# A change to a kernel

A Trainium2 kernel in raw Bass. Each change is traced through the code before it is run; then its result is given, and at the end why.

## The inputs

From the reference program:

~~~python
kernel_name = 'mk_flamingo_gated_d1_seqx_r4_45ca6b'
~~~

The reference program's inputs, by name, type and shape:

~~~text
x: float32 [4, 512, 512]
ctx_512: float32 [4, 64, 128]
g_xattn: float32 [1]
g_ffn: float32 [1]
L0_xattn_Wq: float32 [2048, 512]
L0_xattn_w_kc_q: float32 [16, 128, 384]
L0_xattn_w_kc_kv: float32 [16, 128, 128]
L0_xattn_W_qr: float32 [16, 384, 64]
L0_xattn_W_kr: float32 [16, 128, 64]
L0_xattn_Wo: float32 [512, 2048]
L0_ffn_wq_gate: int32 [1408, 512]
L0_ffn_s_gate: float32 [1408]
L0_ffn_wq_up: int32 [1408, 512]
L0_ffn_s_up: float32 [1408]
L0_ffn_wq_down: int32 [512, 1408]
L0_ffn_s_down: float32 [512]
~~~

## The kernel

This version passes the check below. Parts that the changes do not touch are left out, as marked.

~~~python
import concourse.bass as bass
from concourse import mybir
from contextlib import ExitStack
FP32 = mybir.dt.float32
FP16 = mybir.dt.float16
INT32 = mybir.dt.int32
ALU = mybir.AluOpType
ACT = mybir.ActivationFunctionType
AX = mybir.AxisListType
RMAX = bass.bass_isa.ReduceOp.max
P = 128
B, S, D = 4, 512, 512
H, L = 16, 64
DK = 128
DC = 128
CQ = 384
R = 64
HID = 1408
DCH = D // P
QCH = CQ // P
JCH = HID // P
TPB = S // P
NT = B * TPB
PAIRS = H // 2
BL = B * L
HL = H * L
EPS = 1e-5
ZERO_POINT = 128.0
X_SCALE = 256.0
P_SCALE = 4096.0
TOP = 32768.0
EXACT = 2048.0
TINY = 1e-30
DOWN_J = (3, 3, 3, 2)
PIECES = 3 * 4
# ... lines 36 to 38 left out
def piece_width(n):
    return HID if n < 8 else DOWN_J[n - 8] * D
def t2_at(h):
    return (h // 4) * 4 + (h % 2) * 2 + (h // 2) % 2
def gated_block(nc, x_d, ctx_d, ctx_swapped_d, cos_d, sin_d, gx_d, gf_d, wq_d, wkcq_d, wkckv_d,
                wqr_d, wkr_d, wo_d, wg_d, wu_d, wd_d, sg_d, su_d, sd_d, out_d):
    ctx = ExitStack()
    with ctx:
        def sb(name, shape, dt):
            return ctx.enter_context(nc.sbuf_tensor(name, shape, dt))
        def sem(name):
            return ctx.enter_context(nc.semaphore(name))
        g_region = sb("g_region", [P, 2 * DCH * B * HL], FP16)
        v_region = sb("v_region", [P, PAIRS * 2 * B * D], FP16)
        x_res = sb("x_res", [P, NT, D], FP32)
        work = sb("work", [P, 8192], FP32)
        ident = sb("ident", [P, P], FP32)
        kvt = sb("kvt", [P, BL], FP32)
        down_row = sb("down_row", [P, D], FP32)
        sg = sb("sg", [P, JCH], FP32)
        su = sb("su", [P, JCH], FP32)
# ... lines 60 to 65 stand in the diff
        ln_bias = sb("ln_bias", [P, NT], FP32)
        newton = sb("newton", [P, 3, TPB], FP32)
        spare = sb("spare", [P, TPB * D], FP32)
        row_max = sb("row_max", [P, 2, H], FP32)
        row_sum = sb("row_sum", [P, 2, H], FP32)
        row_inv = sb("row_inv", [P, 2, H], FP32)
        part_max = sb("part_max", [P, 20], FP32)
# ... lines 73 to 78 stand in the diff
        v_all = v_region[:, :].rearrange("p (q s b n) -> p q s b n", q=PAIRS, s=2, b=B)
        g32 = g_region[:, :].bitcast(FP32)
        at = 0
# ... lines 82 to 87 left out
        wkckv = g32[:, at:at + H * DK]
        at += H * DK
        ctx_t = g32[:, at:at + BL]
# ... lines 91 to 96 stand in the diff
        t2 = work[:, 0:H * BL]
        ex = [work[:, i * HL:(i + 1) * HL] for i in range(2)]
        x2t = work[:, 2048:4096].bitcast(FP16).rearrange("p (s c t) -> p s c t", s=2, c=DCH)
        u_t = work[:, 4096:8192]
        a1t = work[:, 4096:4096 + PAIRS * DK].rearrange("p (q k) -> p q k", q=PAIRS)
        pt = work[:, 4096:6144].bitcast(FP16).rearrange("p (i s q t) -> p i s q t", i=2, s=2, q=PAIRS)
        xn = [work[:, 6144 + i * D:6144 + (i + 1) * D] for i in range(2)]
        xt = work[:, 7168:8192].bitcast(FP16).rearrange("p (i s c t) -> p i s c t", i=2, s=2, c=DCH)
# ... lines 105 to 110 stand in the diff
            return g_region[:, k * B * HL:k * B * HL + HOLE]
        def w_hi(n):
# ... lines 113 to 118 stand in the diff
        widest = HOLE // 2
        h_all = v_region[:, PIECES * widest:PIECES * widest + 2 * JCH * S] \
            .rearrange("p (s j t) -> p s j t", s=2, j=JCH)
        w_tmp = v_region[:, PIECES * widest + 2 * JCH * S:PIECES * widest + 2 * JCH * S + 2 * widest].bitcast(FP32)
        ffn_src = [wg_d[:, c, :] for c in range(DCH)] + [wu_d[:, c, :] for c in range(DCH)]
        ffn_src += [wd_d[:, sum(DOWN_J[:k]) * D:sum(DOWN_J[:k + 1]) * D] for k in range(4)]
        psum = ctx.enter_context(nc.psum_tensor("psum", [P, 4096], FP32))
        def slot(n):
            return psum[:, (n % 4) * 1024:(n % 4 + 1) * 1024]
# ... lines 128 to 130 left out
        out_ps = psum[:, 3072:3584]
        xt_ps = psum[:, 3584:4096]
        def gate_ps(j):
# ... lines 134 to 144 stand in the diff
            return sc[:, i:i + 1]
        w_scale = sc[:, 20:23]
        w_inv = sc[:, 23:26]
# ... lines 148 to 151 left out
        keys_loaded = [sem(f"keys_loaded{g}") for g in range(4)]
        wkckv_loaded = sem("wkckv_loaded")
        wq_loaded = [sem(f"wq_loaded{g}") for g in range(4)]
# ... lines 155 to 161 stand in the diff
        rope_step = sem("rope_step")
        kv_ready = sem("kv_ready")
        kr_filled = sem("kr_filled")
        kr_copied = sem("kr_copied")
        a1_filled = sem("a1_filled")
        a1_copied = sem("a1_copied")
# ... lines 168 to 172 left out
        g_hi_ready = sem("g_hi_ready")
        g_lo_ready = sem("g_lo_ready")
        v_filled = sem("v_filled")
# ... lines 176 to 181 stand in the diff
        g_scales_ready = sem("g_scales_ready")
        v_scales_ready = sem("v_scales_ready")
        ffn_scales_ready = sem("ffn_scales_ready")
        big_ready = sem("big_ready")
        tanh_ready = sem("tanh_ready")
        stats_ready = sem("stats_ready")
        meanvar_ready = sem("meanvar_ready")
        x1_stats_ready = sem("x1_stats_ready")
        x1_meanvar_ready = sem("x1_meanvar_ready")
        ln_step = sem("ln_step")
        ln_ready = sem("ln_ready")
# ... lines 193 to 196 left out
        scores_ready = sem("scores_ready")
        row_max_ready = sem("row_max_ready")
        shifted_ready = sem("shifted_ready")
# ... lines 200 to 208 left out
        piece_maxed = sem("piece_maxed")
        piece_cast = sem("piece_cast")
# ... lines 211 to 213 left out
        xn2_ready = sem("xn2_ready")
        x2t_filled = sem("x2t_filled")
        x2t_hi_ready = sem("x2t_hi_ready")
        x2t_lo_ready = sem("x2t_lo_ready")
        gate_filled = sem("gate_filled")
        up_filled = sem("up_filled")
        silu_ready = sem("silu_ready")
        hidden_ready = sem("hidden_ready")
# ... lines 222 to 225 left out
        out_ready = sem("out_ready")
        SLOT_U = PAIRS // 4
        SLOT_V = SLOT_U + H // 4
# ... lines 229 to 237 stand in the diff
            return x_res[:, bass.ds(t, 1), :].rearrange("p a n -> p (a n)")
        block = ctx.enter_context(nc.Block())
        @block.sync
        def _(sp):
            sp.dma_start(ctx_t, ctx_d).then_inc(ctx_loaded, 16)
            sp.dma_start(ctx_s, ctx_swapped_d).then_inc(ctx_loaded, 16)
            sp.dma_start(cos_t, cos_d).then_inc(ctx_loaded, 16)
            sp.dma_start(sin_t, sin_d).then_inc(ctx_loaded, 16)
            sp.dma_start(wkr, wkr_d).then_inc(wkr_loaded, 16)
            sp.dma_start(wkckv, wkckv_d).then_inc(wkckv_loaded, 16)
            for g in range(4):
                sp.dma_start(wo[:, 4 * g:4 * g + 4], wo_d[:, 4 * g:4 * g + 4]).then_inc(wo_loaded[g], 16)
            sp.dma_start(gx[:, :], gx_d.partition_broadcast(P)).then_inc(params_loaded, 16)
            sp.dma_start(gf[:, :], gf_d.partition_broadcast(P)).then_inc(params_loaded, 16)
            sp.dma_start(sg[:, :], sg_d).then_inc(params_loaded, 16)
            sp.dma_start(su[:, :], su_d).then_inc(params_loaded, 16)
            sp.dma_start(down_row[:, :], sd_d.partition_broadcast(P)).then_inc(params_loaded, 16)
            for g in range(4):
                sp.dma_start(wqr[:, 4 * g:4 * g + 4], wqr_d[:, 4 * g:4 * g + 4]).then_inc(keys_loaded[g], 16)
                sp.dma_start(wkcq[:, 4 * g:4 * g + 4], wkcq_d[:, 4 * g:4 * g + 4]).then_inc(keys_loaded[g], 16)
            for g in range(4):
                sp.dma_start(wq[:, 4 * g:4 * g + 4], wq_d[:, 4 * g:4 * g + 4]).then_inc(wq_loaded[g], 16)
            sp.wait_ge(g_scales_ready, 1)
# ... lines 261 to 272 stand in the diff
                sp.wait_ge(piece_cast, PIECES)
                sp.wait_ge(piece_maxed, PIECES)
# ... lines 275 to 281 stand in the diff
                    sp.dma_start(out_d[:, bass.ds(b * TPB + i, 1), :], o_sb[i].rearrange("p (a n) -> p a n", a=1)) \
                        .then_inc(out_stored[i], 16)
            for i in range(TPB):
                sp.wait_ge(out_stored[i], 16 * (B + 1))
        @block.gpsimd
        def _(pool):
# ... lines 288 to 299 left out
                    .then_inc(probs_ready, 1)
            with pool.Fori(0, B - 1) as g:
                for k in range(TPB):
# ... lines 303 to 309 stand in the diff
                        probabilities((B - 1) * TPB + k, k % 2)
            pool.wait_ge(tensor_max, 6)
            nc.gpsimd.partition_all_reduce(all_max[:, 4:8], tens_max[:, 4:8], P, RMAX).then_inc(max_shared, 1)
            pool.wait_ge(big_ready, 1)
            again = pool.value_load(big[0:1, 0:1], min_val=0, max_val=1)
            with pool.If(again != 0):
                pool.wait_ge(attn_ready, NT)
# ... lines 317 to 326 stand in the diff
                    pool.wait_ge(piece_scaled, n + 1)
                    nc.gpsimd.tensor_tensor(w_lo(n), w_tmp[:, 0:w], w_hi(n), ALU.subtract).then_inc(piece_split, 1)
            with pool.Fori(0, B) as b:
                for i in range(TPB):
                    pool.wait_ge(down_scaled, b * TPB + i + 1)
# ... lines 332 to 350 stand in the diff
            for k in range(4):
                act.wait_ge(t2_filled, k + 1)
                nc.scalar.activation(t2[:, k * 1024:(k + 1) * 1024], slot(SLOT_T2 + k), ACT.Copy) \
                    .then_inc(t2_copied, 1)
            def normalise(dst, t):
                return nc.scalar.activation(dst, x_tile(t), ACT.Identity, scale=ln_scale[:, bass.ds(t, 1)],
                                            bias=ln_bias[:, bass.ds(t, 1)])
            act.wait_ge(g_scales_ready, 1)
            for h in range(H):
                act.wait_ge(g_filled, h + 1)
                nc.scalar.activation(g_all[:, 0, :, :, h * L:(h + 1) * L].rearrange("p c b l -> p (c b) l"),
                                     slot(SLOT_G + h).rearrange("p (m l) -> p m l", l=L),
                                     ACT.Copy, scale=s1("g_up")).then_inc(g_hi_ready, 1)
# ... lines 364 to 369 left out
            def attention_period(i, k, scores, probs):
                if scores:
                    act.wait_ge(xt_filled, i + 2)
                    nc.scalar.activation(xt[:, (k + 1) % 2, 0].rearrange("p c t -> p (c t)"), xt_ps, ACT.Copy) \
                        .then_inc(xt_hi_ready, 1)
                if probs:
                    act.wait_ge(pt_filled, i)
                    nc.scalar.activation(pt[:, (k + 1) % 2, 0].rearrange("p q t -> p (q t)"), pt_ps, ACT.Copy,
                                         scale=P_SCALE).then_inc(pt_hi_ready, 1)
                if scores:
                    act.wait_ge(shifted_ready, i + 1)
                    nc.scalar.activation(ex[k % 2], ex[k % 2], ACT.Exp, scale=s1("exp_scale")) \
                        .then_inc(exp_ready, 1)
                    normalise(xn[k % 2], (i + 2) % NT).then_inc(xn_ready, 1)
            for k in range(TPB):
                if k == 2:
# ... lines 386 to 404 stand in the diff
            with act.Fori(0, B) as b:
                for j in range(JCH):
                    act.wait_ge(gate_filled, b * JCH + j + 1)
                    nc.scalar.activation(sil[j % 2], gate_ps(j), ACT.Silu, scale=sg[:, j:j + 1]) \
                        .then_inc(silu_ready, 1)
                    act.wait_ge(hidden_ready, b * JCH + j + 1)
                    nc.scalar.activation(h_all[:, 0, j, :], hid[j % 2], ACT.Copy).then_inc(h_hi_ready, 1)
                    if j in (1, 3, 5, 7):
                        i = j // 2
                        normalise(xn2[i], (b * TPB + TPB + i) % NT).then_inc(xn2_ready, 1)
                first_parts_of_x2t(b + 1, x2t_ps)
        @block.vector
        def _(dve):
# ... lines 418 to 420 left out
            nc.vector.tensor_tensor(by_batch(kvt[:, :]), by_batch(ctx_t),
                                    cos_t.unsqueeze(1).to_broadcast([P, B, L]), ALU.mult).then_inc(rope_step, 1)
            nc.vector.tensor_tensor(by_batch(ctx_s), by_batch(ctx_s),
                                    sin_t.unsqueeze(1).to_broadcast([P, B, L]), ALU.mult).then_inc(rope_step, 1)
            dve.wait_ge(rope_step, 2)
            nc.vector.tensor_tensor(kvt[:, :], kvt[:, :], ctx_s, ALU.add).then_inc(kv_ready, 1)
            maxed = [0]
            def max_of(src):
                nc.vector.tensor_reduce(part_max[:, maxed[0]:maxed[0] + 1], src, AX.X, ALU.max,
                                        apply_absolute_value=True).then_inc(piece_max, 1)
                maxed[0] += 1
            def max_of_four(k):
                dve.wait_ge(piece_max, maxed[0])
                nc.vector.tensor_reduce(tens_max[:, k:k + 1], part_max[:, 4 * k:4 * k + 4], AX.X, ALU.max) \
                    .then_inc(tensor_max, 1)
            steps = [0]
            def step(instruction):
# ... lines 438 to 496 stand in the diff
                var = meanvar[:, :, 1:2].rearrange("p t a -> p (t a)")
                done = [0]
                def after(instruction):
                    instruction.then_inc(ln_step, 1)
                    done[0] += 1
                    dve.wait_ge(ln_step, call * LN_STEPS + done[0])
                after(nc.vector.tensor_scalar(v, var, EPS, None, ALU.add))
                after(nc.vector.tensor_scalar(y.bitcast(INT32), v.bitcast(INT32), 1, None, ALU.logical_shift_right))
                after(nc.vector.tensor_scalar(y.bitcast(INT32), y.bitcast(INT32), -1.0, float(0x5F3759DF),
                                              ALU.mult, ALU.add))
                for _ in range(NEWTONS):
                    after(nc.vector.tensor_tensor(c, y, y, ALU.mult))
                    after(nc.vector.tensor_tensor(c, c, v, ALU.mult))
                    after(nc.vector.tensor_scalar(c, c, -0.5, 1.5, ALU.mult, ALU.add))
                    after(nc.vector.tensor_tensor(y, y, c, ALU.mult))
                after(nc.vector.tensor_scalar(scale, y, X_SCALE, None, ALU.mult))
                nc.vector.scalar_tensor_tensor(out=bias, in0=mean, scalar=-1.0, in1=scale,
# ... lines 514 to 525 stand in the diff
                    out=g_all[:, 1, :, :, h * L:(h + 1) * L].rearrange("p c b l -> p (c b) l"),
# ... lines 527 to 534 stand in the diff
                m = k % 2
                if scores:
                    dve.wait_ge(scores_ready, i + 1)
                    nc.vector.tensor_reduce(row_max[:, m, :], by_head(scores_ps(k)), AX.X, ALU.max) \
                        .then_inc(row_max_ready, 1)
                    dve.wait_ge(row_max_ready, i + 1)
                    nc.vector.tensor_tensor(by_head(ex[m]), by_head(scores_ps(k)),
                                            row_max[:, m, :].unsqueeze(2).to_broadcast([P, H, L]),
                                            ALU.subtract).then_inc(shifted_ready, 1)
                    dve.wait_ge(xt_hi_ready, i + 2)
                    nc.vector.tensor_tensor(xt[:, (k + 1) % 2, 1].rearrange("p c t -> p (c t)"), xt_ps,
                                            xt[:, (k + 1) % 2, 0].rearrange("p c t -> p (c t)"),
                                            ALU.subtract).then_inc(xt_lo_ready, 1)
                if probs:
                    dve.wait_ge(pt_hi_ready, i)
                    nc.vector.scalar_tensor_tensor(out=pt[:, (k + 1) % 2, 1].rearrange("p q t -> p (q t)"),
                                                   in0=pt_ps, scalar=P_SCALE,
                                                   in1=pt[:, (k + 1) % 2, 0].rearrange("p q t -> p (q t)"),
                                                   op0=ALU.mult, op1=ALU.subtract).then_inc(pt_lo_ready, 1)
                if scores:
                    dve.wait_ge(exp_ready, i + 1)
                    nc.vector.tensor_reduce(row_sum[:, m, :], by_head(ex[m]), AX.X, ALU.add) \
                        .then_inc(row_sum_ready, 1)
                    dve.wait_ge(row_sum_ready, i + 1)
                    nc.vector.reciprocal(row_inv[:, m, :], row_sum[:, m, :]).then_inc(row_inv_ready, 1)
                if attn:
                    dve.wait_ge(attn_ready, i - 1)
                    nc.vector.scalar_tensor_tensor(out=x_tile(i - 2), in0=out_ps, scalar=s1("attn_gain"),
                                                   in1=x_tile(i - 2), op0=ALU.mult, op1=ALU.add) \
# ... lines 564 to 579 stand in the diff
            nc.vector.tensor_tensor(xt[:, 0, 1].rearrange("p c t -> p (c t)"), xt_ps,
                                    xt[:, 0, 0].rearrange("p c t -> p (c t)"), ALU.subtract) \
# ... lines 582 to 590 stand in the diff
                    if k == 1:
                        batch_normalisation(g)
            for k in range(TPB):
# ... lines 594 to 598 left out
            def second_parts_of_x2t(b, ps):
                for i in range(TPB):
                    dve.wait_ge(x2t_hi_ready, b * TPB + i + 1)
                    nc.vector.tensor_tensor(x2t[:, 1, :, i * P:(i + 1) * P],
# ... lines 603 to 609 stand in the diff
                                    apply_absolute_value=True).then_inc(tensor_max, 1)
            dve.wait_ge(piece_maxed, PIECES)
            nc.vector.tensor_reduce(tens_max[:, 4:7], ffn_max[:, :].rearrange("p (m n) -> p m n", m=3),
                                    AX.X, ALU.max).then_inc(tensor_max, 1)
            dve.wait_ge(max_shared, 3)
            step(nc.vector.tensor_scalar(w_big, all_max[:, 4:7], EXACT - ZERO_POINT, None, ALU.is_gt))
            step(nc.vector.tensor_reduce(s1("t0"), w_big, AX.X, ALU.max))
            nc.vector.tensor_copy(big[:, :], s1("t0")).then_inc(big_ready, 1)
# ... lines 618 to 623 left out
            step(nc.vector.tensor_tensor(s1("t0"), w_bound[:, 0:1], w_bound[:, 1:2], ALU.mult))
            step(nc.vector.tensor_tensor(s1("t0"), s1("t0"), all_max[:, 7:8], ALU.mult))
# ... lines 626 to 656 left out
        def _(pe):
            pe.wait_ge(wkr_loaded, 16)
            pe.wait_ge(kv_ready, 1)
            for q in range(PAIRS):
                last = nc.tensor.matmul(psum[:, q * BL:(q + 1) * BL], wkr[:, q * P:(q + 1) * P], kvt[:, :],
                                        start=True, stop=True)
                if q % 4 == 3:
                    last.then_inc(kr_filled, 1)
            pe.wait_ge(wkckv_loaded, 16)
            for h in range(H):
                if h in (8, 12):
                    pe.wait_ge(kr_copied, h // 4 - 1)
                last = nc.tensor.matmul(slot(SLOT_U + h // 4)[:, (h % 4) * BL:(h % 4 + 1) * BL],
                                        wkckv[:, h * DK:(h + 1) * DK], kvt[:, :], start=True, stop=True)
# ... lines 671 to 689 stand in the diff
                for c in range(QCH):
                    for h in (2 * q, 2 * q + 1):
                        half = (h % 2) * R
                        last = nc.tensor.matmul(slot(SLOT_A1)[half:half + R, q * DK:(q + 1) * DK],
                                                wqr[:, h, c, :], wkcq[:, h, c, :],
                                                start=c == 0, stop=c == QCH - 1)
                if q % 4 == 3:
                    last.then_inc(a1_filled, 1)
# ... lines 698 to 705 stand in the diff
                                        krt[half:half + R, h // 2, :], start=True, stop=True)
                if h % 4 == 3:
                    last.then_inc(t2_filled, 1)
            for h in range(H):
                if h % 4 == 0:
                    pe.wait_ge(wq_loaded[h // 4], 16)
# ... lines 712 to 715 left out
                for c in range(DCH):
                    last = nc.tensor.matmul(slot(SLOT_G + h)[:, c * BL:(c + 1) * BL], wq[:, h, c * P:(c + 1) * P],
                                            t2[:, t2_at(h) * BL:(t2_at(h) + 1) * BL], start=True, stop=True)
                last.then_inc(g_filled, 1)
            def transpose_rows(dst, src):
                for c in range(DCH):
                    last = nc.tensor.transpose(dst[:, c * P:(c + 1) * P], src[:, c * P:(c + 1) * P], ident[:, :])
# ... lines 723 to 727 left out
            def attention_period(i, k, b, scores, probs, attn):
                if scores:
                    pe.wait_ge(xt_lo_ready, i + 1)
                    if not isinstance(i, int) or i >= 2:
                        pe.wait_ge(shifted_ready, i - 1)
                    m = k % 2
                    for c in range(DCH):
                        for sx, sy in ((0, 0), (0, 1), (1, 0)):
                            for n in range(HL // 512):
                                last = nc.tensor.matmul(scores_ps(k)[:, n * 512:(n + 1) * 512], xt[:, m, sx, c, :],
                                                        g_at(sy, c, b, n), start=c == 0 and sx + sy == 0,
                                                        stop=c == DCH - 1 and sx == 1)
                    last.then_inc(scores_ready, 1)
                    pe.wait_ge(xn_ready, i + 2)
                    transpose_rows(xt_ps, xn[(k + 1) % 2]).then_inc(xt_filled, 1)
                if probs:
                    pe.wait_ge(probs_ready, i)
                    if not isinstance(i, int) or i >= 2:
                        pe.wait_ge(pt_lo_ready, i - 1)
                    for q in range(PAIRS):
                        last = nc.tensor.transpose(pt_ps[:, q * P:(q + 1) * P],
                                                   ex[(k + 1) % 2][:, q * P:(q + 1) * P], ident[:, :])
                    last.then_inc(pt_filled, 1)
                if attn:
                    pe.wait_ge(pt_lo_ready, i - 1)
                    if not isinstance(i, int) or i >= 3:
                        pe.wait_ge(x1_ready, i - 2)
                    bb = b if k % TPB >= 2 else b - 1
                    for q in range(PAIRS):
                        for sx, sy in ((0, 0), (0, 1), (1, 0)):
                            last = nc.tensor.matmul(out_ps, pt[:, k % 2, sx, q, :], v_at(q, sy, bb),
                                                    start=q == 0 and sx + sy == 0,
                                                    stop=q == PAIRS - 1 and sx == 1)
                    last.then_inc(attn_ready, 1)
            pe.wait_ge(ident_ready, 1)
            pe.wait_ge(xn_ready, 1)
            pe.wait_ge(g_lo_ready, H - 3)
            transpose_rows(xt_ps, xn[0]).then_inc(xt_filled, 1)
            pe.wait_ge(g_lo_ready, H)
            for k in range(TPB):
                attention_period(k, k, 0, True, k >= 1, k >= 2)
            with pe.Fori(1, B) as g:
                for k in range(TPB):
                    attention_period(g * TPB + k, k, g, True, True, True)
# ... lines 772 to 781 stand in the diff
                    pe.wait_ge(x2t_lo_ready, b * TPB + TPB)
                    for j in range(JCH):
                        for first, ps, filled, freed in ((0, gate_ps(j), gate_filled, silu_ready),
                                                         (DCH, up_ps(j), up_filled, hidden_ready)):
                            if j >= 2:
                                pe.wait_ge(freed, b * JCH + j - 1)
                            for c in range(DCH):
                                for sx, w in parts:
                                    last = nc.tensor.matmul(ps, w(first + c)[:, j * P:(j + 1) * P], x2t[:, sx, c, :],
# ... lines 791 to 796 stand in the diff
                        if i >= 2:
                            pe.wait_ge(down_scaled, b * TPB + i - 1)
                        for j in range(JCH):
                            n, m = down_piece(j)
                            if i == 0 and j == JCH - 1:
                                pe.wait_ge(h_lo_ready, b * JCH + JCH)
                            for sx, w in parts:
                                last = nc.tensor.matmul(down_ps(i), h_all[:, sx, j, i * P:(i + 1) * P],
                                                        w(8 + n)[:, m * D:(m + 1) * D],
# ... lines 806 to 816 stand in the diff
            pe.wait_ge(big_ready, 1)
            general = pe.value_load(big[0:1, 0:1], min_val=0, max_val=1)
            with pe.If(general != 0):
                pe.wait_ge(piece_split, PIECES)
# ... lines 821 to 871 left out
~~~

## The check

Each version is built for the chip and then run in the instruction-level simulator with its race detector on. The run must end, and the outputs must be finite and agree with the reference within bounds. A version can fail by a data race, a semaphore race, a deadlock, NaN or inf, wrong values, a read of memory that it has not written, or a refusal by the build. The simulator fills memory that was never written with NaN and refuses most reads of bytes that still belong to an earlier tile. The race detector takes semaphore waits and drains, with what follows from them, as order. Queue order serves between TensorE's matmuls and transposes, except in the row-tile case below; on another engine it does not order a compute instruction's write after an earlier compute instruction's read, whatever the distance. It also counts as data races, when nothing orders them, two engines on one PSUM bank and 32-partition quadrant, reads included; two matmuls from different row tiles of one tiling mode into one bank and quadrant; and two Pool instructions in which different Q7 cores both read or both write the same 16 partitions, the cores being counted from each operand's start partition. A wait on an engine's compute instruction covers its earlier compute instructions. Most reads of SBUF or PSUM bytes last written under another tensor's name are refused, padding included.

## Change 1, to the kernel above

~~~diff
--- before.py
+++ after.py
@@ -60,6 +60,8 @@
         sgsu = sb("sgsu", [P, JCH], FP32)
         gx = sb("gx", [P, 1], FP32)
         gf = sb("gf", [P, 1], FP32)
+        x_stats = sb("x_stats", [P, TPB, 6], FP32)
+        x_meanvar = sb("x_meanvar", [P, TPB, 2], FP32)
         stats = sb("stats", [P, TPB, 6], FP32)
         meanvar = sb("meanvar", [P, TPB, 2], FP32)
         ln_scale = sb("ln_scale", [P, NT], FP32)
@@ -73,6 +75,7 @@
         tens_max = sb("tens_max", [P, 8], FP32)
         all_max = sb("all_max", [P, 8], FP32)
         ffn_max = sb("ffn_max", [P, PIECES], FP32)
+        part_sum = sb("part_sum", [P, 8], FP32)
         sc = sb("sc", [P, 32], FP32)
         big = sb("big", [P, 1], INT32)
         g_all = g_region[:, :].rearrange("p (s c b n) -> p s c b n", s=2, c=DCH, b=B)
@@ -91,6 +94,7 @@
         ctx_s = g32[:, at + BL:at + 2 * BL]
         cos_t = g32[:, at + 2 * BL:at + 2 * BL + L]
         sin_t = g32[:, at + 2 * BL + L:at + 2 * BL + 2 * L]
+        at_end = at + 2 * BL + 2 * L
         v32 = v_region[:, :].bitcast(FP32)
         wq = x_res
         wo = v32[:, H * D:2 * H * D].rearrange("p (h n) -> p h n", h=H)
@@ -105,6 +109,7 @@
         sil = [work[:, 4096 + i * S:4096 + (i + 1) * S] for i in range(2)]
         hid = [work[:, 5120 + i * S:5120 + (i + 1) * S] for i in range(2)]
         o_sb = [work[:, 6144 + i * D:6144 + (i + 1) * D] for i in range(TPB)]
+        junk = g_region[:, 2 * at_end:2 * at_end + 4 * D]
         krt = spare[:, :].rearrange("p (q n) -> p q n", q=PAIRS)
         xn2 = [spare[:, i * D:(i + 1) * D] for i in range(TPB)]
         def hole(k):
@@ -113,6 +118,9 @@
             w = piece_width(n)
             return hole(n // 2)[:, (n % 2) * (HOLE // 2):(n % 2) * (HOLE // 2) + w]
         def staged(n):
+            room = (work[:, 2048:4096], hole(6), hole(7))[n % 3]
+            return room.bitcast(INT32)[:, 0:piece_width(n)]
+        def staged_again(n):
             return hole(6 + n % 2).bitcast(INT32)[:, 0:piece_width(n)]
         def w_lo(n):
             return v_region[:, n * (HOLE // 2):n * (HOLE // 2) + piece_width(n)]
@@ -134,11 +142,13 @@
             return psum[:, (j % 2) * 512:(j % 2) * 512 + S]
         def up_ps(j):
             return psum[:, 1024 + (j % 2) * 512:1024 + (j % 2) * 512 + S]
+        def bank(i):
+            return psum[:, i * 512:(i + 1) * 512]
         def x2t_ps(i):
-            return psum[:, 2048 + (i % 2) * 512:2048 + (i % 2) * 512 + D]
+            return bank((4, 5, (JCH - 2) % 2, 2 + (JCH - 2) % 2)[i])
         def down_ps(i):
             return psum[:, 3072 + (i % 2) * 512:3072 + (i % 2) * 512 + D]
-        names = ["g_bound", "g_up", "exp_scale", "v_bound", "v_up", "v_down", "tanh_x", "tanh_f",
+        names = ["g_up", "exp_scale", "v_up", "v_down", "tanh_x", "tanh_f",
                  "attn_gain", "t0", "t1", "h_bound", "h_up", "gate_k", "up_k", "down_k"]
         def s1(name):
             i = names.index(name)
@@ -155,7 +165,7 @@
         wo_loaded = [sem(f"wo_loaded{g}") for g in range(4)]
         x_loaded = [sem(f"x_loaded{g}") for g in range(4)]
         params_loaded = sem("params_loaded")
-        piece_loaded = [sem(f"piece_loaded{k}") for k in range(2)]
+        piece_loaded = [sem(f"piece_loaded{k}") for k in range(3)]
         out_stored = [sem(f"out_stored{k}") for k in range(TPB)]
         ident_zeroed = sem("ident_zeroed")
         ident_ready = sem("ident_ready")
@@ -176,6 +186,7 @@
         v_hi_ready = sem("v_hi_ready")
         v_lo_ready = sem("v_lo_ready")
         piece_max = sem("piece_max")
+        squares_ready = sem("squares_ready")
         tensor_max = sem("tensor_max")
         max_shared = sem("max_shared")
         sc_step = sem("sc_step")
@@ -229,9 +240,8 @@
         SLOT_A1 = SLOT_V + 2 * PAIRS
         SLOT_T2 = SLOT_A1 + 1
         SLOT_G = SLOT_T2 + H // 4
-        def v_slots(q):
-            n = (SLOT_V + 2 * q) % 4
-            return psum[:, n * 1024:(n + 2) * 1024]
+        def v_part(s, v):
+            return v_all[:, v // 2, s, v % 2 * 2:v % 2 * 2 + 2].rearrange("p b n -> p (b n)")
         def by_head(a):
             return a.rearrange("p (h l) -> p h l", h=H)
         def x_tile(t):
@@ -261,12 +271,13 @@
             for g in range(B):
                 sp.wait_ge(g_filled, 4 * g + 4)
                 sp.dma_start(x_res[:, TPB * g:TPB * g + TPB], x_d[:, TPB * g:TPB * g + TPB]).then_inc(x_loaded[g], 16)
-            sp.wait_ge(scores_ready, 3 * TPB)
             for n in range(PIECES):
-                if n >= 2:
-                    sp.wait_ge(piece_cast, n - 1)
-                    sp.wait_ge(piece_maxed, n - 1)
-                sp.dma_start(staged(n), ffn_src[n]).then_inc(piece_loaded[n % 2], 16)
+                if n == 1:
+                    sp.wait_ge(scores_ready, 3 * TPB)
+                if n >= 3:
+                    sp.wait_ge(piece_cast, n - 2)
+                    sp.wait_ge(piece_maxed, n - 2)
+                sp.dma_start(staged(n), ffn_src[n]).then_inc(piece_loaded[n % 3], 16)
             sp.wait_ge(big_ready, 1)
             again = sp.value_load(big[0:1, 0:1], min_val=0, max_val=1)
             with sp.If(again != 0):
@@ -275,7 +286,7 @@
                 for n in range(PIECES):
                     if n >= 2:
                         sp.wait_ge(piece_split, n - 1)
-                    sp.dma_start(staged(n), ffn_src[n]).then_inc(piece_loaded[n % 2], 16)
+                    sp.dma_start(staged_again(n), ffn_src[n]).then_inc(piece_loaded[n % 2], 16)
             with sp.Fori(0, B) as b:
                 for i in range(TPB):
                     sp.wait_ge(out_ready, b * TPB + i + 1)
@@ -303,7 +314,7 @@
                     probabilities(g * TPB + k, k % 2)
             for k in range(TPB):
                 for n in range(3 * k, 3 * k + 3):
-                    pool.wait_ge(piece_loaded[n % 2], 16 * (n // 2 + 1))
+                    pool.wait_ge(piece_loaded[n % 3], 16 * (n // 3 + 1))
                     nc.gpsimd.tensor_scalar(w_hi(n), staged(n), -ZERO_POINT, 1.0, ALU.add, ALU.mult) \
                         .then_inc(piece_cast, 1)
                     if n % 3 == 0:
@@ -317,10 +328,10 @@
                 pool.wait_ge(piece_cast, PIECES)
                 for n in range(PIECES):
                     w, k = piece_width(n), n // 4
-                    pool.wait_ge(piece_loaded[n % 2], 16 * (PIECES // 2 + n // 2 + 1))
+                    pool.wait_ge(piece_loaded[n % 2], 16 * (PIECES // 3 + n // 2 + 1))
                     if n:
                         pool.wait_ge(piece_split, n)
-                    nc.gpsimd.tensor_scalar(w_tmp[:, 0:w], staged(n), -ZERO_POINT, w_scale[:, k:k + 1],
+                    nc.gpsimd.tensor_scalar(w_tmp[:, 0:w], staged_again(n), -ZERO_POINT, w_scale[:, k:k + 1],
                                             ALU.add, ALU.mult).then_inc(tmp_ready, 1)
                     pool.wait_ge(tmp_ready, n + 1)
                     nc.gpsimd.tensor_copy(w_hi(n), w_tmp[:, 0:w]).then_inc(piece_scaled, 1)
@@ -332,19 +343,32 @@
                     nc.gpsimd.tensor_tensor(o_sb[i], o_sb[i], x_tile(b * TPB + i), ALU.add).then_inc(out_ready, 1)
         @block.scalar
         def _(act):
+            squared = [0]
+            def squares_of(w, loaded, g):
+                act.wait_ge(loaded[g], 16)
+                if squared[0] > 0:
+                    act.wait_ge(squares_ready, squared[0])
+                nc.scalar.activation(junk[:, :], w[:, 4 * g:4 * g + 4, :].rearrange("p h n -> p (h n)"), ACT.Square,
+                                     accum_out=part_sum[:, squared[0]:squared[0] + 1]).then_inc(squares_ready, 1)
+                squared[0] += 1
             for k in range(2):
                 act.wait_ge(kr_filled, k + 1)
                 nc.scalar.activation(krt[:, 4 * k:4 * k + 4, :].rearrange("p q n -> p (q n)"), slot(k),
                                      ACT.Copy).then_inc(kr_copied, 1)
             for k in range(4):
+                if k < 3:
+                    squares_of(wo, wo_loaded, k)
                 act.wait_ge(u_filled, k + 1)
                 nc.scalar.activation(u_t[:, k * 1024:(k + 1) * 1024], slot(SLOT_U + k), ACT.Copy) \
                     .then_inc(u_copied, 1)
+            squares_of(wo, wo_loaded, 3)
             act.wait_ge(v_scales_ready, 1)
-            for q in range(PAIRS):
-                act.wait_ge(v_filled, q + 1)
-                nc.scalar.activation(v_all[:, q, 0].rearrange("p b n -> p (b n)"), v_slots(q),
-                                     ACT.Copy, scale=s1("v_up")).then_inc(v_hi_ready, 1)
+            for v in range(2 * PAIRS):
+                act.wait_ge(v_filled, v + 1)
+                nc.scalar.activation(v_part(0, v), slot(SLOT_V + v), ACT.Copy, scale=s1("v_up")) \
+                    .then_inc(v_hi_ready, 1)
+                if v >= 12:
+                    squares_of(wq, wq_loaded, v - 12)
             act.wait_ge(params_loaded, 80)
             nc.scalar.activation(s1("tanh_x"), gx[:, :], ACT.Tanh).then_inc(tanh_ready, 1)
             nc.scalar.activation(s1("tanh_f"), gf[:, :], ACT.Tanh).then_inc(tanh_ready, 1)
@@ -386,19 +410,22 @@
                     act.wait_ge(ln_ready, 2)
                 attention_period(k, k, True, k >= 1)
             act.wait_ge(ln_ready, B)
-            with act.Fori(1, B) as g:
+            with act.Fori(1, B - 1) as g:
                 for k in range(TPB):
                     attention_period(g * TPB + k, k, True, True)
+            act.wait_ge(ln_ready, B + 1)
+            for k in range(TPB):
+                attention_period((B - 1) * TPB + k, k, True, True)
+                normalise(xn2[k], k).then_inc(xn2_ready, 1)
             def first_parts_of_x2t(b, ps):
                 for i in range(TPB):
                     act.wait_ge(x2t_filled, b * TPB + i + 1)
                     nc.scalar.activation(x2t[:, 0, :, i * P:(i + 1) * P],
                                          ps(i).rearrange("p (c t) -> p c t", c=DCH), ACT.Copy) \
                         .then_inc(x2t_hi_ready, 1)
-            act.wait_ge(ln_ready, B + 1)
-            for i in range(TPB):
-                normalise(xn2[i], i).then_inc(xn2_ready, 1)
-            first_parts_of_x2t(0, gate_ps)
+            act.wait_ge(piece_cast, PIECES - 2)
+            act.wait_ge(piece_maxed, PIECES - 2)
+            first_parts_of_x2t(0, bank)
             attention_period(NT, 0, False, True)
             act.wait_ge(ffn_scales_ready, 1)
             act.wait_ge(ln_ready, 2 * B)
@@ -438,59 +465,54 @@
                 instruction.then_inc(sc_step, 1)
                 steps[0] += 1
                 dve.wait_ge(sc_step, steps[0])
-            def fold_scales(first, bound, up):
-                step(nc.vector.tensor_tensor(s1("t0"), all_max[:, first:first + 1],
-                                             all_max[:, first + 1:first + 2], ALU.mult))
-                step(nc.vector.tensor_scalar(s1(bound), s1("t0"), float(DK), TINY, ALU.mult, ALU.max))
-                step(nc.vector.reciprocal(s1("t1"), s1(bound)))
-                step(nc.vector.tensor_scalar(s1(up), s1("t1"), TOP, None, ALU.mult))
+            def sum_of_four(k, g):
+                dve.wait_ge(squares_ready, 4 * g + 4)
+                nc.vector.tensor_reduce(tens_max[:, k:k + 1], part_sum[:, 4 * g:4 * g + 4], AX.X, ALU.add) \
+                    .then_inc(tensor_max, 1)
+            def fold_scales(first, up):
+                largest, squares = all_max[:, first:first + 1], all_max[:, first + 1:first + 2]
+                t0, t1 = s1("t0"), s1("t1")
+                step(nc.vector.tensor_scalar(t0, largest, largest, float(DK) ** 2, ALU.mult, ALU.mult))
+                step(nc.vector.tensor_scalar(t0, t0, squares, TINY, ALU.mult, ALU.max))
+                step(nc.vector.tensor_scalar(t1.bitcast(INT32), t0.bitcast(INT32), 1, None, ALU.logical_shift_right))
+                step(nc.vector.tensor_scalar(t1.bitcast(INT32), t1.bitcast(INT32), -1.0, float(0x5F3759DF),
+                                             ALU.mult, ALU.add))
+                step(nc.vector.tensor_scalar(s1(up), t1, 0.9 * TOP, None, ALU.mult))
+                step(nc.vector.reciprocal(t1, s1(up)))
             for k in range(4):
                 dve.wait_ge(u_copied, k + 1)
                 max_of(u_t[:, k * 1024:(k + 1) * 1024])
             max_of_four(0)
-            for g in range(4):
-                dve.wait_ge(wo_loaded[g], 16)
-                max_of(wo[:, 4 * g:4 * g + 4, :].rearrange("p h n -> p (h n)"))
-            max_of_four(1)
+            sum_of_four(1, 0)
             dve.wait_ge(max_shared, 1)
-            fold_scales(0, "v_bound", "v_up")
-            nc.vector.tensor_scalar(s1("v_down"), s1("v_bound"), 1.0 / (TOP * P_SCALE), None, ALU.mult) \
+            fold_scales(0, "v_up")
+            nc.vector.tensor_scalar(s1("v_down"), s1("t1"), 1.0 / P_SCALE, None, ALU.mult) \
                 .then_inc(v_scales_ready, 1)
-            def max_of_wq(g):
-                dve.wait_ge(wq_loaded[g], 16)
-                max_of(wq[:, 4 * g:4 * g + 4, :].rearrange("p h n -> p (h n)"))
-            for q in range(PAIRS):
-                dve.wait_ge(v_hi_ready, q + 1)
-                nc.vector.scalar_tensor_tensor(
-                    out=v_all[:, q, 1].rearrange("p b n -> p (b n)"), in0=v_slots(q), scalar=s1("v_up"),
-                    in1=v_all[:, q, 0].rearrange("p b n -> p (b n)"),
-                    op0=ALU.mult, op1=ALU.subtract).then_inc(v_lo_ready, 1)
-                if q >= PAIRS - 2:
-                    max_of_wq(q - PAIRS + 2)
+            for v in range(2 * PAIRS):
+                dve.wait_ge(v_hi_ready, v + 1)
+                if v == 2 * PAIRS - 2:
+                    dve.wait_ge(v_filled, v + 2)
+                nc.vector.scalar_tensor_tensor(out=v_part(1, v), in0=slot(SLOT_V + v), scalar=s1("v_up"),
+                                               in1=v_part(0, v), op0=ALU.mult, op1=ALU.subtract) \
+                    .then_inc(v_lo_ready, 1)
             for k in range(2):
                 dve.wait_ge(a1_filled, k + 1)
                 nc.vector.tensor_copy(a1t[:, 4 * k:4 * k + 4].rearrange("p q k -> p (q k)"),
                                       slot(SLOT_A1)[:, k * 512:(k + 1) * 512]).then_inc(a1_copied, 1)
-            max_of_wq(2)
-            max_of_wq(3)
-            max_of_four(2)
             for k in range(4):
                 dve.wait_ge(t2_copied, k + 1)
                 max_of(t2[:, k * 1024:(k + 1) * 1024])
-            max_of_four(3)
+            max_of_four(2)
+            sum_of_four(3, 1)
             dve.wait_ge(max_shared, 2)
-            fold_scales(2, "g_bound", "g_up")
-            nc.vector.tensor_scalar(s1("exp_scale"), s1("g_bound"), 1.0 / (TOP * X_SCALE), None, ALU.mult) \
+            fold_scales(2, "g_up")
+            nc.vector.tensor_scalar(s1("exp_scale"), s1("t1"), 1.0 / X_SCALE, None, ALU.mult) \
                 .then_inc(g_scales_ready, 1)
             dve.wait_ge(tanh_ready, 2)
             step(nc.vector.tensor_tensor(s1("attn_gain"), s1("tanh_x"), s1("v_down"), ALU.mult))
-            def statistics(i, at):
-                return nc.vector.bn_stats(stats[:, at, :], x_tile(i))
-            def aggregate(at):
-                return nc.vector.bn_aggr(meanvar[:, at, :], stats[:, at, :])
             NEWTONS = 3
             LN_STEPS = 3 + 4 * NEWTONS + 1
-            def normalisation(call, first):
+            def normalisation(call, first, meanvar):
                 v, y, c = (newton[:, m, :] for m in range(3))
                 scale, bias = ln_scale[:, bass.ds(first, TPB)], ln_bias[:, bass.ds(first, TPB)]
                 mean = meanvar[:, :, 0:1].rearrange("p t a -> p (t a)")
@@ -514,12 +536,12 @@
                                                op0=ALU.mult, op1=ALU.mult).then_inc(ln_ready, 1)
             def x_statistics(t):
                 dve.wait_ge(x_loaded[t // TPB], 16)
-                statistics(t, t % TPB).then_inc(stats_ready, 1)
+                nc.vector.bn_stats(x_stats[:, t % TPB, :], x_tile(t)).then_inc(stats_ready, 1)
                 dve.wait_ge(stats_ready, t + 1)
-                aggregate(t % TPB).then_inc(meanvar_ready, 1)
+                nc.vector.bn_aggr(x_meanvar[:, t % TPB, :], x_stats[:, t % TPB, :]).then_inc(meanvar_ready, 1)
                 if t % TPB == TPB - 1:
                     dve.wait_ge(meanvar_ready, t + 1)
-                    normalisation(t // TPB, t - TPB + 1)
+                    normalisation(t // TPB, t - TPB + 1, x_meanvar)
             for h in range(H):
                 dve.wait_ge(g_hi_ready, h + 1)
                 nc.vector.scalar_tensor_tensor(
@@ -527,8 +549,8 @@
                     in0=slot(SLOT_G + h).rearrange("p (m l) -> p m l", l=L), scalar=s1("g_up"),
                     in1=g_all[:, 0, :, :, h * L:(h + 1) * L].rearrange("p c b l -> p (c b) l"),
                     op0=ALU.mult, op1=ALU.subtract).then_inc(g_lo_ready, 1)
-                if h >= H - 2 * TPB:
-                    x_statistics(h - (H - 2 * TPB))
+                if 8 <= h < 8 + TPB:
+                    x_statistics(h - 8)
             def hold():
                 dve.wait_ge(tanh_ready, 2)
             def attention_period(i, k, scores, probs, attn):
@@ -564,16 +586,17 @@
                         .then_inc(x1_ready, 1)
                     hold()
                     dve.wait_ge(x1_ready, i - 1)
-                    statistics(i - 2, (k + 2) % TPB).then_inc(x1_stats_ready, 1)
+                    nc.vector.bn_stats(stats[:, (k + 2) % TPB, :], x_tile(i - 2)).then_inc(x1_stats_ready, 1)
                     hold()
                     dve.wait_ge(x1_stats_ready, i - 1)
-                    aggregate((k + 2) % TPB).then_inc(x1_meanvar_ready, 1)
+                    nc.vector.bn_aggr(meanvar[:, (k + 2) % TPB, :], stats[:, (k + 2) % TPB, :]) \
+                        .then_inc(x1_meanvar_ready, 1)
             def batch_normalisation(g):
                 dve.wait_ge(x1_meanvar_ready, g * TPB)
-                normalisation(B - 1 + g, (g - 1) * TPB)
+                normalisation(B - 1 + g, (g - 1) * TPB, meanvar)
             def maxima_of_pieces(n0, n1):
                 for n in range(n0, n1):
-                    dve.wait_ge(piece_loaded[n % 2], 16 * (n // 2 + 1))
+                    dve.wait_ge(piece_loaded[n % 3], 16 * (n // 3 + 1))
                     nc.vector.tensor_reduce(ffn_max[:, n:n + 1], staged(n), AX.X, ALU.max,
                                             apply_absolute_value=True).then_inc(piece_maxed, 1)
             dve.wait_ge(xt_hi_ready, 1)
@@ -582,9 +605,8 @@
                 .then_inc(xt_lo_ready, 1)
             for k in range(TPB):
                 attention_period(k, k, True, k >= 1, k >= 2)
-                if k < 2:
-                    for t in range(TPB):
-                        x_statistics((2 + k) * TPB + t)
+                for t in range(TPB + 3 * k, TPB + 3 * k + 3):
+                    x_statistics(t)
             with dve.Fori(1, B - 1) as g:
                 for k in range(TPB):
                     attention_period(g * TPB + k, k, True, True, True)
@@ -603,7 +625,7 @@
                                             ps(i).rearrange("p (c t) -> p c t", c=DCH),
                                             x2t[:, 0, :, i * P:(i + 1) * P], ALU.subtract) \
                         .then_inc(x2t_lo_ready, 1)
-            second_parts_of_x2t(0, gate_ps)
+            second_parts_of_x2t(0, bank)
             attention_period(NT, 0, False, True, True)
             step(nc.vector.tensor_tensor(sgsu[:, :], sg[:, :], su[:, :], ALU.mult))
             nc.vector.tensor_reduce(tens_max[:, 7:8], sgsu[:, :], AX.X, ALU.max,
@@ -671,19 +693,21 @@
                 if h % 4 == 3:
                     last.then_inc(u_filled, 1)
             pe.wait_ge(u_copied, 4)
-            for q in range(PAIRS):
-                if q % 2 == 0:
-                    pe.wait_ge(wo_loaded[q // 2], 16)
-                if q >= 2:
-                    pe.wait_ge(v_lo_ready, q - 1)
-                for b in range(B):
+            for v in range(2 * PAIRS):
+                q = v // 2
+                if v % 4 == 0:
+                    pe.wait_ge(wo_loaded[v // 4], 16)
+                if v >= 4:
+                    pe.wait_ge(v_lo_ready, v - 3)
+                for m in range(2):
+                    b = v % 2 * 2 + m
                     for h in (2 * q, 2 * q + 1):
                         half = (h % 2) * L
                         at_u = h * BL + b * L
-                        last = nc.tensor.matmul(v_slots(q)[half:half + L, b * D:(b + 1) * D],
+                        last = nc.tensor.matmul(slot(SLOT_V + v)[half:half + L, m * D:(m + 1) * D],
                                                 u_t[:, at_u:at_u + L], wo[:, h, :], start=True, stop=True)
                 last.then_inc(v_filled, 1)
-            pe.wait_ge(v_lo_ready, PAIRS - 1)
+            pe.wait_ge(v_lo_ready, 2 * PAIRS - 3)
             for q in range(PAIRS):
                 if q % 2 == 0:
                     pe.wait_ge(keys_loaded[q // 2], 32)
@@ -698,8 +722,10 @@
             for h in range(H):
                 if h % 8 == 0:
                     pe.wait_ge(a1_copied, h // 8 + 1)
-                if h == 4:
-                    pe.wait_ge(v_lo_ready, PAIRS)
+                if h % 4 == 0 and h < 12:
+                    pe.wait_ge(v_lo_ready, 2 * PAIRS - 2 + h // 4)
+                elif h == 12:
+                    pe.wait_ge(a1_copied, 2)
                 half = (h % 2) * R
                 at_h = (t2_at(h) % 4) * BL
                 last = nc.tensor.matmul(slot(SLOT_T2 + h // 4)[:, at_h:at_h + BL], a1t[half:half + R, h // 2, :],
@@ -772,10 +798,6 @@
             def transpose_batch(b, ps):
                 for i in range(TPB):
                     pe.wait_ge(xn2_ready, b * TPB + i + 1)
-                    if not isinstance(b, int):
-                        pe.wait_ge(x2t_lo_ready, b * TPB + max(i - 1, 0))
-                    elif i >= 2:
-                        pe.wait_ge(x2t_lo_ready, i - 1)
                     transpose_rows(ps(i), xn2[i]).then_inc(x2t_filled, 1)
             def feed_forward(parts):
                 with pe.Fori(0, B) as b:
@@ -791,6 +813,8 @@
                                                             start=c == 0 and (sx, w) == parts[0],
                                                             stop=c == DCH - 1 and (sx, w) == parts[-1])
                             last.then_inc(filled, 1)
+                    pe.wait_ge(silu_ready, b * JCH + JCH - 1)
+                    pe.wait_ge(hidden_ready, b * JCH + JCH - 1)
                     transpose_batch(b + 1, x2t_ps)
                     pe.wait_ge(h_lo_ready, b * JCH + JCH - 1)
                     for i in range(TPB):
@@ -806,11 +830,10 @@
                                                         start=j == 0 and (sx, w) == parts[0],
                                                         stop=j == JCH - 1 and (sx, w) == parts[-1])
                         last.then_inc(down_filled, 1)
-            pe.wait_ge(shifted_ready, NT - 1)
-            transpose_batch(0, gate_ps)
+            pe.wait_ge(shifted_ready, NT)
+            transpose_batch(0, bank)
             attention_period(NT, 0, B, False, True, True)
             attention_period(NT + 1, 1, B, False, False, True)
-            pe.wait_ge(shifted_ready, NT)
             pe.wait_ge(pt_lo_ready, NT)
             pe.wait_ge(xt_lo_ready, NT + 1)
             pe.wait_ge(piece_cast, PIECES)
~~~

### Trace

1. The diff, hunk by hunk.
- Buffers: adds `x_stats`, `x_meanvar` and `part_sum` [P,8]. `at_end` marks the end of the staging in `g_region`, and `junk` is 2048 FP16 columns after it.
- Staging: `staged(n)` becomes three rooms (`work[:, 2048:4096]`, `hole(6)`, `hole(7)`), and `staged_again` keeps two. `piece_loaded` has three entries.
- PSUM and names: `bank(i)` is new, `x2t_ps` moves to banks 4, 5, 1, 3, and the `_bound` names go.
- SP: piece 0 loads before the `scores_ready` wait, and slot reuse goes by `n - 2`.
- Pool: counts become `n % 3`, `n // 3`, and `PIECES // 3` in the second pass.
- ACT: Square accumulations of `wo` and `wq`, V copies in 16 parts, `xn2` within the last batch, and a wait on ten pieces before `x2t`.
- DVE: sums of squares replace maxima of `wo` and `wq`, `fold_scales` uses an inverse square root, V goes by parts, and the statistics move.
- PE: 16 V slots, new waits before A1 and T2, and `x2t` transposes guarded by `silu_ready`, `hidden_ready` and `shifted_ready`.

2. Junk buffer. Do the Square outputs collide with anything? With `wkr` 1024, `wqr` 3072, `wkcq` 6144 and `wkckv` 2048 columns, plus 640 for the context and rotary tables, `at_end` would be 12928. That puts `junk` at FP16 25856 to 27904 of 32768. The lines that place the first operands are left out, so the sum is only indicative. Each Square after the first waits on `squares_ready`. The final G data goes over `junk` only after `g_scales_ready`, which follows DVE's wait for `squares_ready` 8.

3. V over `wo`. `wo` head h lies at v32 column 8192 + 512h, and pair q of `v_all` at 2048q. For v = 8, q = 4, ACT writes over head 0 after `v_filled` 9, when heads 0 to 9 have been used. The squares of `wo` are complete because `v_scales_ready` follows `squares_ready` 4. For v = 14, DVE writes the s = 1 half of q = 7, which begins at head 14, and PE still needs head 14 for v = 15. The line `dve.wait_ge(v_filled, v + 2)` waits for 16. PE at v = 15 needs `v_lo_ready` 12, already given by then, so no cycle forms.

4. PSUM slots. `SLOT_V` is 6, `SLOT_A1` 22, `SLOT_T2` 23. v = 0 uses slot 2, v = 4 again slot 2 after `v_lo_ready` 1, and v = 15 slot 1 after 12. A1 takes slot 2, last used by v = 12, and waits for 13. T2 takes slot 3 (v = 13, waits 14), slot 0 (15), slot 1 (16), then slot 2 after `a1_copied` 2. All four reuses are covered.

5. Maxima, traced by counter. `maxed = [0]`, and `max_of` writes `part_max[:, maxed[0]:maxed[0] + 1]`. The four calls on `u_t` write columns 0, 1, 2, 3 and leave `maxed[0]` at 4. `max_of_four(0)` waits `piece_max` 4 and reads `part_max[:, 0:4]`. This one matches.

6. The four calls on `wo` are gone, and `sum_of_four(1, 0)` reads `part_sum[:, 0:4]` without touching `maxed`. `max_of_wq` is gone too. The next `max_of` calls are therefore those on `t2`, with `maxed[0]` 4, 5, 6, 7: columns 4 to 7 are written, and the counter ends at 8.

7. Then comes `max_of_four(2)`. Its body is printed in the kernel and no hunk touches it: it waits for `piece_max` 8, satisfied, and reads `part_max[:, 4 * k:4 * k + 4]`, which is columns 8 to 11. Who writes those? In the old text they belonged to `wq`, after eight earlier calls. In the new text no printed call of `max_of` reaches counter 8 before this read. The DVE lines left out before it (418 to 420) come ahead of the definition of `maxed`. The Pool lines 288 to 299 are unseen, but nothing printed suggests an initial fill of `part_max`. The operand is 16 bytes per partition never written, which the simulator holds as NaN.

8. Consequence. The result goes to `tens_max[:, 2:3]`, then through the second all-reduce into `all_max[:, 2:3]`, then to `fold_scales(2, "g_up")` and `exp_scale`. The read is unconditional and lies on the only path to `g_scales_ready`. The `tensor_max` count itself still reaches 4, so no deadlock comes before it.

9. `sum_of_four(3, 1)`: `part_sum` columns 4 to 7 are written by the `wq` Squares, after v = 12 to 15, and `squares_ready` 8 is awaited. The new sums are right in indexing, in contrast to the maximum beside them.

10. Piece 0 early. SP starts it after `g_filled` 16 and `g_scales_ready`, so PE and DVE reads of `t2` are over, and `ex` ends at column 2048. `w_hi(0)` goes into `hole(0)`, still G data of early batches. Pool reaches it after `probabilities` of tiles 0 to 11. Those depend on exponentials made after `scores_ready` 12, though the exact wait lies in left-out lines. Pieces 3, 6, 9 reuse the room after casts and maxima 1, 4, 7. `x2t` is written after ten of each, so piece 9 has been read.

11. Second-pass counts. Each `piece_loaded` entry has 64 after twelve pieces. The second pass waits on 16 * (4 + n // 2 + 1), which begins at 80. Consistent.

12. `x2t` banks. The first transposes use banks 0 to 3 after `shifted_ready` 16, by which all score reads are over. In the loop they use 4, 5, 1, 3. The gate and up banks 1 and 3 belong to j = 9, and waits on `silu_ready` and `hidden_ready` for 10 cover them.

13. Weighing. The slot arithmetic, V overlap and staging close on the printed waits. The mismatch between the running counter (columns 4 to 7) and the fixed index (columns 8 to 11) in `max_of_four(2)` does not close. It occurs on every schedule and early, before any attention tile. NaN in later values would only be its result. The forecast is a read of never-written memory at `part_max[:, 8:12]`.

Verdict before the run: it reads memory that it has not written, or goes out of bounds (chance of passing: 4 in 100).

### Result

The version read memory that it had not written, or went out of bounds.

~~~text
RuntimeError: Attempt to read data for sbuf tensor part_max (id: 29) accessed memory that's uninitialized
~~~

## Trying a fix

Step 7 found this fault: the message's `part_max` is the operand of `max_of_four(2)`, columns 8 to 11, while the `t2` maxima fill 4 to 7. The reader must follow `maxed[0]`. `sum_of_four` needs no such repair, since `g` picks its columns.

~~~diff
--- before.py
+++ after.py
@@ -459,5 +459,5 @@
             def max_of_four(k):
                 dve.wait_ge(piece_max, maxed[0])
-                nc.vector.tensor_reduce(tens_max[:, k:k + 1], part_max[:, 4 * k:4 * k + 4], AX.X, ALU.max) \
+                nc.vector.tensor_reduce(tens_max[:, k:k + 1], part_max[:, maxed[0] - 4:maxed[0]], AX.X, ALU.max) \
                     .then_inc(tensor_max, 1)
             steps = [0]
~~~

The two printed calls now read columns 0 to 3 and 4 to 7, all of which their `piece_max` waits cover. The destination and every semaphore count stay as they were, so the patch itself adds no ordering. What remains is what the early stop hid: the looser scales from sums of squares, the early piece 0, and the PSUM reuse in the last batch. Their printed waits close, but some of their partners are left out. Chance of passing: 80 in 100.

The patched version passed the check.

The pass confirms the index and shows no second fault on the simulated run; the patched version was not run on a chip. The patch cures the fault: both printed calls read the columns just written. No order is added and nothing of the change is given up. The second wait, for `piece_max` 8, covers columns 0 to 7, and the second call reads the last four of them. The patch relies on four `max_of` calls before each reader. What the left-out lines do in the last batch was not tested alone.

## Why change 1 failed

The rule that decides the case comes from the check: a version can fail by a read of memory that it has not written, even when the wait before it is met. A wait on `piece_max` orders the reader after the writers and says nothing of which columns they wrote.

Before the change, the `u_t`, `wo` and `wq` calls filled columns 0 to 11 ahead of `max_of_four(2)`, so index and counter agreed.

By the code, a chip would be harmed too: the `t2` maxima would never enter `g_up` and `exp_scale`.

The trace in hindsight. Steps 5 to 7 decided it, and the failing run bore out the read they named.

One statement is false. Step 1 says "the `_bound` names go"; only `g_bound` and `v_bound` go, and `h_bound` stays in `names`. Nothing later depended on it.

Step 2's sum recounts correctly but rests on left-out placement lines, as it said. Step 10 partly rests on left-out Pool lines. Step 7's doubt about an unseen fill is settled by the message. The V overlap, PSUM slots, staging counts and `x2t` banks named no second fault, and the patched version passed with them unaltered.

To carry over. When a change adds, removes or moves calls of a helper that advances a counter at trace time, list the columns the remaining calls write and compare them with every reader that still uses a fixed index. A wait built from the same counter can be met while the read lies beyond what was written.
